# A change to a kernel

A Trainium2 kernel in Tile. Each change is traced through the code before it is run; then its result is given, and at the end why.

## The inputs

The reference program's inputs, by name, type and shape:

~~~text
x: float32 [4, 512, 512]
ctx_2048: float32 [4, 512, 512]
mask_Bx1xS2_ff0: float32 [4, 1, 512]
L0_attn_W_in: float32 [512, 1536]
L0_attn_b_in: float32 [1536]
L0_attn_W_out: float32 [512, 512]
L0_attn_b_out: float32 [512]
L0_attn_gamma: float32 [512]
L0_attn_beta: float32 [512]
L0_ffn_W_q: float32 [512, 128]
L0_ffn_keys: float32 [2, 64, 64]
L0_ffn_down_embed: float32 [1024, 512]
L0_ffn_up_embed: float32 [1024, 512]
L0_ffn_gate_w: float32 [512, 2048]
L0_ffn_up_w: float32 [512, 2048]
L0_ffn_down_w: float32 [2048, 512]
~~~

## The kernel

This version passes the check below. Lines that stand in the diff are not repeated here, as marked.

~~~python
from contextlib import ExitStack
import numpy as np
import concourse.bass as bass
import concourse.tile as tile
from concourse import mybir
from concourse.masks import make_identity
from concourse._compat import with_exitstack
F32 = mybir.dt.float32
FPR = mybir.dt.float32r
BF = mybir.dt.bfloat16
I32 = mybir.dt.int32
U32 = mybir.dt.uint32
AF = mybir.ActivationFunctionType
ALU = mybir.AluOpType
AX = mybir.AxisListType
TC = dict(schedule_with_timeline_sim=True)
B, S, D = 4, 512, 512
P = 128
NT = S // P
KC = D // P
FF = 2048
NPAIR = FF // 256
NKEY = 64
TOPK = 8
# ... lines 25 to 31 stand in the diff
def kernel_body(
    ctx: ExitStack,
    tc: tile.TileContext,
    x: bass.AP,
    ctx_in: bass.AP,
    mask: bass.AP,
    w_in: bass.AP,
    b_in: bass.AP,
    w_out: bass.AP,
    b_out: bass.AP,
    gamma: bass.AP,
    beta: bass.AP,
    w_q: bass.AP,
    keys: bass.AP,
    table: bass.AP,
    gate_w: bass.AP,
    up_w: bass.AP,
    down_w: bass.AP,
    trig: bass.AP,
    out: bass.AP,
):
    nc = tc.nc
    ve, sc, gp, pe = nc.vector, nc.scalar, nc.gpsimd, nc.tensor
    def pool(name, bufs, **kw):
        return ctx.enter_context(tc.tile_pool(name=name, bufs=bufs, **kw))
    const = pool("const", 1)
    xp = pool("xp", 1)
    wm = pool("wm", 12)
    ot = pool("ot", 11)
    raw = pool("raw", 2)
    xtp = pool("xtp", 4)
    xh = pool("xh", 4)
# ... lines 64 to 70 stand in the diff
    psA = pool("psA", 4, space=bass.MemoryType.PSUM)
    psB = pool("psB", 2, space=bass.MemoryType.PSUM)
    psC = pool("psC", 2, space=bass.MemoryType.PSUM)
    cnt = [0]
    def T(pl, shape, dt=F32, tag="t"):
        cnt[0] += 1
        import sys
        fr = sys._getframe(1)
        if fr.f_code.co_name in ("acc",):
            fr = fr.f_back
        loc = fr.f_locals
        lab = fr.f_code.co_name + "".join(f"_{k}{loc[k]}" for k in ("b", "p", "t", "f", "c", "kc", "pr") if isinstance(loc.get(k), int))
        return pl.tile(shape, dt, tag=tag, name=f"{lab}_{tag}{cnt[0]}")
    def acc(pl):
        return T(pl, [P, 512])
    X = [[T(xp, [P, D], F32, f"x{b}_{t}") for t in range(NT)] for b in range(B)]
    def load_x(b):
        for t in range(NT):
            nc.sync.dma_start(X[b][t], x[b, t * P : (t + 1) * P, :])
    w_in_r = w_in.rearrange("(k p) f -> p k f", p=P)
    w_out_r = w_out.rearrange("(h k p) f -> h p k f", h=2, p=P)
    def split(dst_hi, dst_lo, src, lo_eng):
        h = sc.copy(dst_hi, src)
        lo_eng.tensor_tensor(dst_lo, src, f32(dst_hi), ALU.subtract)
        return h
    load_x(0)
    in_raw = {}
    def load_in(c):
        r = T(ot, [P, KC, 256])
        nc.sync.dma_start(r, w_in_r[:, :, c * 256 : (c + 1) * 256])
        in_raw[c] = r
    load_in(2)
    gcol = T(const, [P, KC], F32, "gcol")
    bcol = T(const, [P, KC], F32, "bcol")
    qcol = T(const, [P, 12], F32, "qcol")
    with nc.allow_non_contiguous_dma(reason="small columns"):
        nc.scalar.dma_start(gcol, gamma.rearrange("(k p) -> p k", p=P))
        nc.scalar.dma_start(bcol, beta.rearrange("(k p) -> p k", p=P))
        nc.scalar.dma_start(qcol, b_in.rearrange("(k p) -> p k", p=P))
    load_in(3)
    load_in(4)
    load_in(5)
    load_x(1)
    trg = T(ot, [P, 2, S])
    nc.sync.dma_start(trg, trig.rearrange("p (c s) -> p c s", c=2))
    load_in(0)
# ... lines 117 to 122 stand in the diff
    ident = T(const, [P, P], F32, "ident")
    make_identity(nc, ident)
    identb = T(const, [P, P], BF, "identb")
    gp.tensor_copy(identb, ident)
    mhalf = T(const, [P, 8], F32, "mhalf")
    gp.memset(mhalf, -0.5)
    ones = T(const, [P, P], F32, "ones")
    gp.memset(ones, 1.0)
    iota8 = T(const, [P, TOPK], F32, "iota8")
    for m in range(TOPK):
        gp.memset(iota8[:, m : m + 1], float(m))
    amx = T(const, [P, B * NT], F32, "amx")
    amc = T(const, [P, 2 * B], F32, "amc")
    sc_col = T(const, [P, 8], F32, "sccol")
    WI = {}
    def split_in(c, eng):
        h, l = T(wm, [P, KC, 256], FPR), T(wm, [P, KC, 256], FPR)
        split(h, l, in_raw[c], eng)
        WI[c] = (h, l)
    def w_in_chunk(c):
        h, l = WI[c // 2]
        cs = slice((c % 2) * P, (c % 2 + 1) * P)
        return [(h[:, k, cs], l[:, k, cs]) for k in range(KC)]
    oh, ol = [None] * KC, [None] * KC
    gates = {}
    def gate(inst, key):
        if key in gates:
            tc.add_manual_dep(
                getattr(inst, "ins", inst),
                gates[key],
                mybir.DependencyInfo(mybir.DependencyClass.NoSync, mybir.DependencyReason.DATA),
                reason="slots",
            )
    def mark(inst, key):
        gates[key] = getattr(inst, "ins", inst).name
    def load_wout():
        for h2 in range(2):
            r = T(raw, [P, 2, 512])
            nc.sync.dma_start(r, w_out_r[h2])
            h, l = T(ot, [P, 2, 512], FPR), T(ot, [P, 2, 512], FPR)
            gate(split(h, l, r, gp), "kv1")
            for j in range(2):
                oh[2 * h2 + j] = h[:, j, :]
                ol[2 * h2 + j] = l[:, j, :]
    def mm3(ps, triples, start=True, stop=True):
        n = len(triples)
        last = None
        for i, (lh, ll, rh, rl) in enumerate(triples):
            pe.matmul(ps, lh, rh, start=start and i == 0, stop=False)
            pe.matmul(ps, lh, rl, start=False, stop=False)
            last = pe.matmul(ps, ll, rh, start=False, stop=stop and i == n - 1)
        return last
    def stats(mv, src):
        st = T(sm, [P, 6], F32, "st")
        ve.bn_stats(st, src)
        ve.bn_aggr(mv, st)
    def rstd(rs, var, n):
# ... lines 180 to 222 stand in the diff
        xn = ln_state[b][2]
        ps = acc(psC)
        for t in range(NT):
            pe.transpose(ps[:, t * P : (t + 1) * P], xn[t][:, kc * P : (kc + 1) * P], ident)
        v = T(vp, [P, S])
        sc.activation(v, ps, AF.Identity, bias=bcol[:, kc : kc + 1], scale=gcol[:, kc : kc + 1])
        sc.copy(XTh[b][:, kc, :], v)
        ve.tensor_tensor(XTl[b][:, kc, :], v, f32(XTh[b][:, kc, :]), ALU.subtract)
    KV = {}
    def kv_chunk(b, w, c):
        ps = acc(psA)
        ch = 4 * (w + 1) + c
        wc = w_in_chunk(ch)
        last = mm3(
            ps, [(wc[k][0], wc[k][1], XTh[b][:, k, :], XTl[b][:, k, :]) for k in range(KC)]
        )
        if c % 2 == 0:
            KV[b, w, c // 2] = T(ot, [P, 2, S])
        bias = qcol[:, ch : ch + 1]
        last = sc.activation(KV[b, w, c // 2][:, c % 2, :], ps, AF.Identity, bias=bias)
        q = T(yt, [P, S])
        sc.activation(q, ps, AF.Square, bias=bias)
        if c == 0:
            KV[b, w] = q
        else:
# ... lines 248 to 254 stand in the diff
                pe.matmul(
                    pss[:, w * NT + t : w * NT + t + 1],
                    KV[b, w][:, t * P : (t + 1) * P],
                    ones[:, 0:1],
                    start=True,
                    stop=True,
                )
        ss = T(sm, [P, 8], F32, "ss")
# ... lines 263 to 268 stand in the diff
        ve.tensor_tensor(
            dg,
            ident.unsqueeze(1).broadcast_to([P, NT, P]),
            r4.unsqueeze(2).broadcast_to([P, NT, P]),
            ALU.mult,
# ... lines 274 to 296 stand in the diff
        ve.tensor_scalar(am[:, 0:2], am[:, 0:2], 0.25, 0.5, ALU.mult, ALU.add)
        ve.tensor_scalar(am[:, 2:4], am[:, 2:4], 0.5, 0.5, ALU.mult, ALU.add)
        Acol[b] = am
    YT = {}
    def q_chunk(b, c):
        ps = acc(psB)
        wc = w_in_chunk(c)
        mm3(ps, [(wc[k][0], wc[k][1], XTh[b][:, k, :], XTl[b][:, k, :]) for k in range(KC)])
        y = T(yq, [P, S])
        ve.tensor_scalar(y, ps, qcol[:, c : c + 1], Acol[b][:, c : c + 1], ALU.add, ALU.mult)
        h, l = T(yt, [P, S], FPR), T(yt, [P, S], FPR)
        sc.copy(h, y)
        i = gp.tensor_tensor(l, y, f32(h), ALU.subtract)
        YT.setdefault(b, []).append((h, l))
        return i
    OP = {}
    def out_mm(b, t, ks):
        if t not in OP:
            OP[t] = acc(psA)
        cs = slice(t * P, (t + 1) * P)
        mm3(
            OP[t],
            [(YT[b][k][0][:, cs], YT[b][k][1][:, cs], oh[k], ol[k]) for k in ks],
# ... lines 320 to 338 stand in the diff
        ve.reciprocal(m1, m1)
# ... lines 340 to 352 stand in the diff
        i = sc.activation(y, src, AF.Copy, scale=sc_col[:, col : col + 1])
        m = T(xh, [P, 512])
        sc.activation(m, y, AF.Copy, scale=float(2.0**20))
        mi = m.bitcast(I32)
        ve.tensor_scalar(mi, mi, 0x7F800000, 0x00400000, ALU.bitwise_and, ALU.bitwise_or)
        ve.scalar_tensor_tensor(y, m, 1.5 * 2.0**14, y, ALU.max, ALU.add)
# ... lines 359 to 381 stand in the diff
            nc.sync.dma_start(mk, mask[b].broadcast_to([P, D]))
            CQ[b, "m"] = mk
# ... lines 384 to 425 stand in the diff
                [
                    (h[:, k, fs], l[:, k, fs], XTh[b][:, k, :], XTl[b][:, k, :])
                    for k in range(KC)
                ],
            )
            pss.append(ps)
        s = T(vp, [P, S])
        sc.activation(s, pss[0], AF.Silu)
        hh = T(yq, [P, S])
        ve.tensor_tensor(hh, s, pss[1], ALU.mult)
        h, l = T(yt, [P, S], FPR), T(yt, [P, S], FPR)
        sc.copy(h, hh)
        ve.tensor_tensor(l, hh, f32(h), ALU.subtract)
# ... lines 439 to 445 stand in the diff
            cs = slice(t * P, (t + 1) * P)
            mm3(
                ACCS[b][t],
                [(hl[0][:, cs], hl[1][:, cs], wh[:, j, :], wl[:, j, :])],
# ... lines 450 to 480 stand in the diff
            v8 = lambda tl, c: tl[:, c : c + 64].rearrange("p (a k) -> p a k", k=8)
            v16 = lambda tl: tl[:, 0:128].rearrange("p (a t k) -> p a t k", t=2, k=8)
            R[p] = dict(
                m8=v16(fb),
                i8=v16(ub),
                s8=v8(fb, 128),
                e=v8(fb, 192),
                uf=v8(fb, 256),
                xf=v8(fb, 320),
                sel=(v8(fb, 384), v8(fb, 448)),
                pk=v8(ub, 128),
                u=v8(ub, 192),
            )
        r = R[p]
        ps = acc(psC)
        for tt in range(4):
            T8 = half * 4 + tt
            for t in range(2):
                z = Z[p + 2 * t].rearrange("p j h -> p (j h)")
                pe.matmul(
                    ps[:, (tt * 2 + t) * 64 : (tt * 2 + t + 1) * 64],
                    z[:, T8 * P : (T8 + 1) * P],
                    keyT[:, t, :],
                    start=True,
                    stop=True,
                )
        s = T(vp, [P, 4, 2, 64])
        sc.copy(s, ps.rearrange("p (a t k) -> p a t k", a=4, t=2))
        for tt in range(4):
            T8 = half * 4 + tt
            for t in range(2):
                ve.max(r["m8"][:, T8, t, :], s[:, tt, t, :])
                ve.max_index(r["i8"][:, T8, t, :], r["m8"][:, T8, t, :], s[:, tt, t, :])
    def route_topk(p, half):
        r = R[p]
        al = T(xh, [P, 4, 8, 8])
        for tt in range(4):
            T8 = half * 4 + tt
            ve.tensor_tensor(
                al[:, tt],
                r["m8"][:, T8, 0, :].unsqueeze(2).broadcast_to([P, 8, 8]),
                r["m8"][:, T8, 1, :].unsqueeze(1).broadcast_to([P, 8, 8]),
                ALU.add,
            )
            flat = al[:, tt].rearrange("p a b -> p (a b)")
            ve.max(r["s8"][:, T8, :], flat)
            ve.max_index(r["pk"][:, T8, :], r["s8"][:, T8, :], flat)
    def route_finish(p):
        r = R[p]
        s8 = r["s8"]
        ix, sel = r["e"], r["sel"]
        for t, (op, a) in enumerate(((ALU.logical_shift_right, 3), (ALU.bitwise_and, 7))):
            u, uf, xf, so = r["u"], r["uf"], r["xf"], r["sel"][t]
            ve.tensor_scalar(u, r["pk"], a, None, op)
            ve.tensor_copy(uf, u)
            ve.tensor_copy(xf, r["i8"][:, :, t, :])
            oh8 = T(xh, [P, 8, 8, 8])
            ve.tensor_tensor(
                oh8.rearrange("p a k m -> p (a k) m"),
                uf.rearrange("p a k -> p (a k)").unsqueeze(2).broadcast_to([P, 64, 8]),
                iota8.unsqueeze(1).broadcast_to([P, 64, 8]),
                ALU.is_equal,
            )
            ve.tensor_tensor(oh8, oh8, xf.unsqueeze(2).broadcast_to([P, 8, 8, 8]), ALU.mult)
            ve.tensor_reduce(so, oh8, AX.X, ALU.add)
        ve.scalar_tensor_tensor(ix, sel[0], float(NKEY), sel[1], ALU.mult, ALU.add)
        idx = T(const, [P, 8, 8], U32, f"idx_{p}")
        ve.tensor_copy(idx, ix)
        near, far = r["uf"], r["xf"]
        ve.tensor_scalar(near, ix, float(NEXP - 1), None, ALU.is_lt)
        e = r["sel"][0]
        ve.tensor_tensor(e, s8, s8[:, :, 0:1].broadcast_to([P, 8, 8]), ALU.subtract)
        sc.activation(e, e, AF.Exp)
        sm8 = T(sm, [P, 8], F32, "sm8")
        ve.tensor_reduce(sm8, e, AX.X, ALU.add)
        ve.reciprocal(sm8, sm8)
        w = T(const, [P, 8, 9], F32, f"w_{p}")
        ve.tensor_tensor(e, e, sm8.unsqueeze(2).broadcast_to([P, 8, 8]), ALU.mult)
        ve.tensor_tensor(w[:, :, 0:8], e, near, ALU.mult)
        ve.tensor_tensor(far, e, w[:, :, 0:8], ALU.subtract)
        ve.tensor_reduce(w[:, :, 8:9], far, AX.X, ALU.add)
        R[p] = (w, idx)
    EX = {}
    G = []
    LAST = {}
    def load_last():
        g = T(ot, [P, 2 * D])
        nc.sync.dma_start(g, table[NEXP - 1 : NEXP, :].broadcast_to([P, 2 * D]))
        LAST["g"] = g
    def make_gather():
        for _ in range(6):
            g = T(ot, [P, 2 * D])
            gate(gp.memset(g, 0.0), "q3")
            G.append(g)
    def expert_gather(b, t, k):
        _, idx = R[b // 2]
        i = (b % 2) * 4 + t
        n = EX.get("n", 0)
        EX["n"] = n + 1
        g = G[n % 6]
        gp.indirect_dma_start(
            out=g,
            out_offset=None,
            in_=table,
            in_offset=bass.IndirectOffsetOnAxis(ap=idx[:, i, k : k + 1], axis=0),
            bounds_check=NEXP - 2,
# ... lines 587 to 740 stand in the diff
    "mask_Bx1xS2_ff0",
    "L0_attn_W_in",
    "L0_attn_b_in",
    "L0_attn_W_out",
    "L0_attn_b_out",
    "L0_attn_gamma",
    "L0_attn_beta",
    "L0_ffn_W_q",
    "L0_ffn_keys",
    "table",
    "L0_ffn_gate_w",
    "L0_ffn_up_w",
    "L0_ffn_down_w",
    "trig",
]
_OUTS = [((4, 512, 512), "float32")]
def _layout(inputs):
    a = {k: np.asarray(v) for k, v in inputs.items()}
    rot = D // 2
    perm = np.concatenate([np.arange(0, rot, 2), np.arange(1, rot, 2), np.arange(rot, D)])
    cols = np.concatenate([perm, D + perm, 2 * D + perm])
    a["L0_attn_W_in"] = a["L0_attn_W_in"][:, cols]
    a["L0_attn_b_in"] = a["L0_attn_b_in"][cols]
    a["L0_attn_W_out"] = a["L0_attn_W_out"][perm, :]
    a["table"] = np.concatenate([a.pop("L0_ffn_down_embed"), a.pop("L0_ffn_up_embed")], axis=1)
    inv = np.float32(1) / np.power(10000.0, np.arange(0, rot, 2) / rot).astype(np.float32)
    ang = (np.arange(S, dtype=np.float32)[:, None] * inv[None, :]).astype(np.float64)
    a["trig"] = np.concatenate([np.cos(2 * ang).T, np.sin(2 * ang).T], axis=1).astype(np.float32)
    return a
def kernel(**inputs):
    import concourse.bacc as _bacc
    import concourse.tile as _tile
    from concourse.bass_utils import run_bass_kernel_spmd as _run
    data = _layout(inputs)
    nc = _bacc.Bacc("TRN2", target_bir_lowering=False, num_devices=1)
    arrays, args = {}, []
    for name in _INS:
        a = np.ascontiguousarray(data[name])
        arrays[f"in_{name}_dram"] = a
        args.append(
            nc.dram_tensor(
                f"in_{name}_dram", a.shape, mybir.dt.from_np(a.dtype), kind="ExternalInput"
            ).ap()
        )
    for i, (shape, dtype) in enumerate(_OUTS):
        args.append(
            nc.dram_tensor(
                f"out_{i}_dram", shape, mybir.dt.from_np(np.dtype(dtype)), kind="ExternalOutput"
            ).ap()
        )
    with _tile.TileContext(nc, **TC) as tc:
        kernel_body(tc, *args)
    r = _run(nc, [arrays], core_ids=[0])
    return r.results[0]["out_0_dram"]
~~~

## The check

Each version is built for the chip and then run in the instruction-level simulator with its race detector on. The run must end, and the outputs must be finite and agree with the reference within bounds. A version can fail by a data race, a semaphore race, a deadlock, NaN or inf, wrong values, a read of memory that it has not written, or a refusal by the build. The simulator fills memory that was never written with NaN and refuses most reads of bytes that still belong to an earlier tile. Tile gives a tile its slot at its first write; tiles of one tag take their slots in the order in which the code first writes them, while other ready work may be reordered; a deadlock over slots is found when the kernel is built. The race detector takes semaphore waits and drains, with what follows from them, as order. Queue order serves between TensorE's matmuls and transposes, except in the row-tile case below; on another engine it does not order a compute instruction's write after an earlier compute instruction's read, whatever the distance. It also counts as data races, when nothing orders them, two engines on one PSUM bank and 32-partition quadrant, reads included; two matmuls from different row tiles of one tiling mode into one bank and quadrant; and two Pool instructions in which different Q7 cores both read or both write the same 16 partitions, the cores being counted from each operand's start partition. A wait on an engine's compute instruction covers its earlier compute instructions. Most reads of SBUF or PSUM bytes last written under another tensor's name are refused, padding included.

## Change 1, to the kernel above

~~~diff
--- before.py
+++ after.py
@@ -25,7 +25,7 @@
 NEXP = 1024
 LN_EPS = 1e-5
 FP8_MAX = 448.0
-HP = 150
+HP = 0
 def f32(ap):
     return ap.bitcast(F32)
 @with_exitstack
@@ -64,7 +64,7 @@
     vp = pool("vp", 2)
     yq = pool("yq", 2)
     qb = pool("qb", 2)
-    qt = pool("qt", 2)
+    qt = pool("qt", 1)
     yt = pool("yt", 8)
     bm = pool("bm", 1)
     sm = pool("sm", 3)
@@ -117,6 +117,8 @@
     load_in(1)
     bo = T(bm, [P, D])
     nc.sync.dma_start(bo, b_out.rearrange("(o f) -> o f", o=1).broadcast_to([P, D]))
+    wq = T(const, [P, KC, P], F32, "wq")
+    nc.sync.dma_start(wq, w_q.rearrange("(k p) f -> p k f", p=P))
     keyT = T(const, [P, 2, NKEY], F32, "keyT")
     for h in range(2):
         nc.sync.dma_start(keyT[h * 64 : (h + 1) * 64], keys.rearrange("t d k -> d t k"))
@@ -180,43 +182,38 @@
         v = T(sm, [P, n], F32, f"vpe{n}")
         ve.tensor_scalar(v, var, LN_EPS, None, ALU.add)
         gp.tensor_tensor(rs, v, mhalf[:, 0:n], ALU.pow)
-    def layernorm(dst, src):
+    LN = {}
+    def ln_a(key, src):
         mv = T(sm, [P, 2], F32, "mv")
         stats(mv, src)
         rs = T(sm, [P, 1], F32, "rs")
         rstd(rs, mv[:, 1:2], 1)
+        LN[key] = (mv, rs)
+    def ln_b(key, dst, src):
+        mv, rs = LN.pop(key)
         ve.tensor_scalar(dst, src, mv[:, 0:1], rs, ALU.subtract, ALU.mult)
-    def transpose_split(tiles, dst_hi, dst_lo, col):
-        for i, src in enumerate(tiles):
-            ps = acc(psC)
-            for kc in range(KC):
-                pe.transpose(ps[:, kc * P : (kc + 1) * P], src[:, kc * P : (kc + 1) * P], ident)
-            c0 = (col + i) * P
-            psv = ps.rearrange("p (k c) -> p k c", k=KC)
-            sc.copy(dst_hi[:, :, c0 : c0 + P], psv)
-            ve.tensor_tensor(
-                dst_lo[:, :, c0 : c0 + P], psv, f32(dst_hi[:, :, c0 : c0 + P]), ALU.subtract
-            )
     XTh, XTl = [None] * B, [None] * B
     ln_state = {}
-    def ln1_tile(b, t):
-        if t == 0:
+    def ln1_a(b, ts):
+        if b not in ln_state:
             ln_state[b] = (
                 T(sm, [P, NT, 2], F32, "mv4"),
                 T(sm, [P, NT], F32, "rs4"),
                 [T(xh, [P, D]) for _ in range(NT)],
             )
         mv, rs, xn = ln_state[b]
-        stats(mv[:, t, :], X[b][t])
-        if t % 2 == 1:
-            rstd(rs[:, t - 1 : t + 1], mv[:, t - 1 : t + 1, 1], 2)
-            for u in (t - 1, t):
-                ve.tensor_scalar(
-                    xn[u], X[b][u], mv[:, u, 0:1], rs[:, u : u + 1], ALU.subtract, ALU.mult
-                )
-    def ln1_bias(b):
-        for t in range(NT):
-            gp.tensor_tensor(X[b][t], X[b][t], bo, ALU.add)
+        for t in ts:
+            stats(mv[:, t, :], X[b][t])
+        t0, n = ts[0], len(ts)
+        rstd(rs[:, t0 : t0 + n], mv[:, t0 : t0 + n, 1], n)
+    def ln1_b(b, ts):
+        mv, rs, xn = ln_state[b]
+        for t in ts:
+            ve.tensor_scalar(
+                xn[t], X[b][t], mv[:, t, 0:1], rs[:, t : t + 1], ALU.subtract, ALU.mult
+            )
+    def ln1_bias(b, t):
+        gp.tensor_tensor(X[b][t], X[b][t], bo, ALU.add)
     def ln1_transpose(b, kc):
         if kc == 0:
             XTh[b], XTl[b] = T(xtp, [P, KC, S], FPR), T(xtp, [P, KC, S], FPR)
@@ -248,7 +245,8 @@
             gp.tensor_tensor(KV[b, w], KV[b, w], q, ALU.add)
         return last
     Acol = {}
-    def a_chain(b):
+    CH = {}
+    def chain_a(b):
         pss = acc(psC)
         for w in range(2):
             for t in range(NT):
@@ -263,6 +261,9 @@
         ve.tensor_copy(ss, pss[:, 0:8])
         rr = T(sm, [P, 8], F32, "rr")
         gp.tensor_tensor(rr, ss, mhalf, ALU.pow)
+        CH[b] = rr
+    def chain_b(b):
+        rr = CH[b]
         r4 = T(sm, [P, NT], F32, "r4")
         ve.tensor_tensor(r4, rr[:, 0:NT], rr[:, NT : 2 * NT], ALU.mult)
         dg = T(yq, [P, NT, P])
@@ -274,23 +275,31 @@
         )
         psr = acc(psC)
         pe.matmul(psr, ones, dg.rearrange("p t c -> p (t c)"), start=True, stop=True)
-        rb = psr.unsqueeze(1).broadcast_to([P, 2, S])
+        CH[b] = psr
+    def chain_c(b):
+        rb = CH[b].unsqueeze(1).broadcast_to([P, 2, S])
         K0, K2, V0, V2 = KV[b, 0, 0], KV[b, 0, 1], KV[b, 1, 0], KV[b, 1, 1]
-        am = T(sm, [P, 8], F32, "am")
         ve.tensor_tensor(K0, K0, rb, ALU.mult)
         xc = T(ot, [P, 2, S])
         gp.tensor_tensor(xc[:, 0, :], K0[:, 0, :], V0[:, 1, :], ALU.mult)
         gp.tensor_tensor(xc[:, 1, :], K0[:, 1, :], V0[:, 0, :], ALU.mult)
         gp.tensor_tensor(xc[:, 0, :], xc[:, 0, :], xc[:, 1, :], ALU.add)
         ve.tensor_tensor(K2, K2, rb, ALU.mult)
-        def ttr(o, i0, i1, a):
-            ve.tensor_tensor_reduce(o, i0, i1, 1.0, 0.0, ALU.mult, ALU.add, am[:, a : a + 1])
+        CH[b] = (xc, T(sm, [P, 8], F32, "am"))
+    def ttr(b, o, i0, i1, a):
+        am = CH[b][1]
+        ve.tensor_tensor_reduce(o, i0, i1, 1.0, 0.0, ALU.mult, ALU.add, am[:, a : a + 1])
+    def chain_d(b):
+        K0, K2, V2 = KV[b, 0, 0], KV[b, 0, 1], KV[b, 1, 1]
         for j in range(2):
-            ttr(V2[:, j, :], K2[:, j, :], V2[:, j, :], 2 + j)
-        ttr(V0, K0, V0, 4)
+            ttr(b, V2[:, j, :], K2[:, j, :], V2[:, j, :], 2 + j)
+    def chain_e(b):
+        xc, am = CH[b]
+        K0, V0 = KV[b, 0, 0], KV[b, 1, 0]
+        ttr(b, V0, K0, V0, 4)
         ve.tensor_tensor(V0[:, 0, :], V0[:, 0, :], V0[:, 1, :], ALU.subtract)
-        ttr(V0[:, 0, :], V0[:, 0, :], trg[:, 0, :], 5)
-        ttr(xc[:, 0, :], xc[:, 0, :], trg[:, 1, :], 6)
+        ttr(b, V0[:, 0, :], V0[:, 0, :], trg[:, 0, :], 5)
+        ttr(b, xc[:, 0, :], xc[:, 0, :], trg[:, 1, :], 6)
         ve.tensor_tensor(am[:, 5:6], am[:, 5:6], am[:, 6:7], ALU.subtract)
         ve.tensor_tensor(am[:, 0:1], am[:, 4:5], am[:, 5:6], ALU.add)
         ve.tensor_tensor(am[:, 1:2], am[:, 4:5], am[:, 5:6], ALU.subtract)
@@ -320,19 +329,26 @@
             start=ks[0] == 0,
             stop=ks[-1] == KC - 1,
         )
-    def out_fin(b, t):
+    def out_a(b, t):
         ps = OP.pop(t)
         xt = X[b][t]
         ve.scalar_tensor_tensor(xt, xt, 2.0, ps, ALU.mult, ALU.add)
-        layernorm(xt, xt)
+        ln_a((b, t), xt)
+    def out_b(b, t):
+        xt = X[b][t]
+        ln_b((b, t), xt, xt)
         ve.tensor_reduce(
             amx[:, b * NT + t : b * NT + t + 1], xt, AX.X, ALU.max, apply_absolute_value=True
         )
-    def global_max(col_dst, src, bias):
+    GM = {}
+    def gmax_a(src):
         m = T(sm, [P, 1], F32, "gm")
         ve.tensor_reduce(m, src, AX.X, ALU.max)
         ps = acc(psC)
         pe.transpose(ps[0:1, 0:P], m, ident)
+        GM["p"] = ps
+    def gmax_b():
+        ps = GM["p"]
         m1 = T(sm, [1, 1], F32, "gm1")
         ve.tensor_reduce(m1, ps[0:1, 0:P], AX.X, ALU.max)
         ve.tensor_scalar(m1, m1, 1e-12, None, ALU.max)
@@ -340,13 +356,11 @@
         ve.tensor_scalar(m1, m1, FP8_MAX, None, ALU.mult)
         ps2 = acc(psC)
         pe.matmul(ps2[:, 0:1], ones[0:1, :], m1, start=True, stop=True)
-        ve.tensor_copy(sc_col[:, col_dst : col_dst + 1], ps2[:, 0:1])
+        GM["q"] = ps2
+    def gmax_c(c):
+        ve.tensor_copy(sc_col[:, c : c + 1], GM["q"][:, 0:1])
         ve.tensor_scalar(
-            sc_col[:, col_dst + 1 : col_dst + 2],
-            sc_col[:, col_dst : col_dst + 1],
-            float(2.0**20),
-            None,
-            ALU.mult,
+            sc_col[:, c + 1 : c + 2], sc_col[:, c : c + 1], float(2.0**20), None, ALU.mult
         )
     def quantize(dst, src, col):
         y = T(yq, [P, 512])
@@ -359,23 +373,22 @@
         ve.scalar_tensor_tensor(dst, m, 1.5 * 2.0**14, y, ALU.max, ALU.subtract, reverse1=True)
         return i
     ctx_r = ctx_in.rearrange("b (k p) f -> b p k f", p=P)
-    def ctx_amax(b):
-        for h in range(2):
-            r = T(raw, [P, 2, 512])
-            nc.sync.dma_start(r, ctx_r[b, :, 2 * h : 2 * h + 2, :])
-            ve.tensor_reduce(
-                amc[:, 2 * b + h : 2 * b + h + 1], r, AX.XY, ALU.max, apply_absolute_value=True
-            )
+    def ctx_amax(b, h):
+        r = T(raw, [P, 2, 512])
+        nc.sync.dma_start(r, ctx_r[b, :, 2 * h : 2 * h + 2, :])
+        ve.tensor_reduce(
+            amc[:, 2 * b + h : 2 * b + h + 1], r, AX.XY, ALU.max, apply_absolute_value=True
+        )
     CQ = {}
-    def ctx_quant(b):
-        cq = T(ot, [P, KC, 512], BF)
-        for h in range(2):
-            r = T(raw, [P, 2, 512])
-            nc.sync.dma_start(r, ctx_r[b, :, 2 * h : 2 * h + 2, :])
-            for j in range(2):
-                gate(quantize(cq[:, 2 * h + j, :], r[:, j, :], 2), "kv3")
-        CQ[b] = cq
-    def cross_tile(b, t, first):
+    def ctx_quant(b, k):
+        if k == 0:
+            CQ[b] = T(ot, [P, KC, 512], BF)
+        if k % 2 == 0:
+            CQ["r"] = T(raw, [P, 2, 512])
+            nc.sync.dma_start(CQ["r"], ctx_r[b, :, k : k + 2, :])
+        gate(quantize(CQ[b][:, k, :], CQ["r"][:, k % 2, :], 2), "kv3")
+    CT = {}
+    def c_quant(b, t):
         xt = X[b][t]
         if t == 0:
             mk = T(bm, [P, D])
@@ -384,42 +397,70 @@
         q = T(qb, [P, D], BF)
         quantize(q, xt, 0)
         gp.tensor_tensor(xt, xt, CQ[b, "m"], ALU.add)
+        CT[b, t] = q
+    def c_mm(b, t, pool=None):
+        xt = X[b][t]
+        q = CT.pop((b, t))
         pst = T(psC, [P, KC, P], BF)
         for k in range(KC):
             pe.transpose(pst[:, k, :], q[:, k * P : (k + 1) * P], identb)
         qT = T(qt, [P, KC, P], BF)
         sc.copy(qT, pst)
-        ps = acc(psB if first else psC)
+        ps = acc(pool or psC)
         for k in range(KC):
             pe.matmul(ps, qT[:, k, :], CQ[b][:, k, :], start=k == 0, stop=k == KC - 1)
         ve.scalar_tensor_tensor(xt, ps, sc_col[:, 4:5], xt, ALU.mult, ALU.add)
-        layernorm(xt, xt)
-    def x2t_tile(b, t):
+        ln_a((b, t), xt)
+    def c_norm(b, t):
+        ln_b((b, t), X[b][t], X[b][t])
+    def x2_transpose(b, t, build, q, pool=None):
+        src = X[b][t]
+        ps = acc(pool or psC)
+        for kc in range(KC):
+            pe.transpose(ps[:, kc * P : (kc + 1) * P], src[:, kc * P : (kc + 1) * P], ident)
+        psv = ps.rearrange("p (k c) -> p k c", k=KC)
+        if build:
+            if t == 0:
+                XTh[b], XTl[b] = T(xtp, [P, KC, S], FPR), T(xtp, [P, KC, S], FPR)
+            cs = slice(t * P, (t + 1) * P)
+            hi = XTh[b][:, :, cs]
+            sc.copy(hi, psv)
+            ve.tensor_tensor(XTl[b][:, :, cs], psv, f32(hi), ALU.subtract)
+        if q:
+            xf = T(vp, [P, KC, P])
+            sc.copy(xf, psv)
+            query(b, t, xf)
+    Z = {}
+    def query(b, t, xf):
+        ps = acc(psC)
+        for k in range(KC):
+            pe.matmul(ps[:, 0:P], wq[:, k, :], xf[:, k, :], start=k == 0, stop=k == KC - 1)
         if t == 0:
-            XTh[b], XTl[b] = T(xtp, [P, KC, S], FPR), T(xtp, [P, KC, S], FPR)
-        transpose_split([X[b][t]], XTh[b], XTl[b], t)
+            Z[b] = T(ot, [P, S, 2])
+            gp.memset(Z[b], 0.0)
+        for h in range(2):
+            hs = slice(h * 64, (h + 1) * 64)
+            sc.copy(Z[b][hs, t * P : (t + 1) * P, h], ps[hs, 0:P])
     gate_r = gate_w.rearrange("(k p) f -> p k f", p=P)
     up_r = up_w.rearrange("(k p) f -> p k f", p=P)
     down_r = down_w.rearrange("(f p) d -> p f d", p=P)
     WP = {}
-    def load_pair(key, pr):
-        tiles = []
+    def load_w(key, pr, w):
         fs = slice(pr * 256, (pr + 1) * 256)
-        for src in (gate_r[:, :, fs], up_r[:, :, fs], down_r[:, 2 * pr : 2 * pr + 2, :]):
-            shp = [P] + [int(s) for s in src.shape[1:]]
-            r = T(raw, shp)
-            nc.sync.dma_start(r, src)
-            h, l = T(wm, shp, FPR), T(wm, shp, FPR)
-            gate(split(h, l, r, gp), "kv3")
-            tiles.append((h, l))
-        WP[key, pr] = tiles
+        src = (gate_r[:, :, fs], up_r[:, :, fs], down_r[:, 2 * pr : 2 * pr + 2, :])[w]
+        shp = [P] + [int(v) for v in src.shape[1:]]
+        r = T(raw, shp)
+        nc.sync.dma_start(r, src)
+        h, l = T(wm, shp, FPR), T(wm, shp, FPR)
+        gate(split(h, l, r, gp), "kv3")
+        WP[key, pr, w] = (h, l)
     ACCS = {}
     def mlp_gu(b, f):
         pr, j = f // 2, f % 2
         fs = slice(j * P, (j + 1) * P)
         pss = []
         for w in range(2):
-            h, l = WP[b, pr][w]
+            h, l = WP[b, pr, w]
             ps = acc(psB)
             mm3(
                 ps,
@@ -439,7 +480,7 @@
         return h, l
     def mlp_down(b, f, hl):
         pr, j = f // 2, f % 2
-        wh, wl = WP[b, pr][2]
+        wh, wl = WP[b, pr, 2]
         if f == 0:
             ACCS[b] = [acc(psA) for _ in range(NT)]
         for t in range(NT):
@@ -450,31 +491,15 @@
                 start=f == 0,
                 stop=f == 2 * NPAIR - 1,
             )
-    def final_tile(b, t):
-        xt = X[b][t]
-        ve.tensor_tensor(xt, xt, ACCS[b][t], ALU.add)
+    def final_add(b, t):
+        ve.tensor_tensor(X[b][t], X[b][t], ACCS[b][t], ALU.add)
+    def final_a(b, t):
+        ln_a((b, t), X[b][t])
+    def final_b(b, t):
         o = T(xh, [P, D])
-        layernorm(o, xt)
+        ln_b((b, t), o, X[b][t])
         nc.sync.dma_start(out[b, t * P : (t + 1) * P, :], o)
-    WQ = {}
-    Z = {}
     R = {}
-    def load_wq():
-        r = T(raw, [P, KC, P])
-        nc.sync.dma_start(r, w_q.rearrange("(k p) f -> p k f", p=P))
-        h, l = T(yt, [P, KC, P], FPR), T(yt, [P, KC, P], FPR)
-        split(h, l, r, gp)
-        WQ["w"] = (h, l)
-    def query(b):
-        h, l = WQ["w"]
-        ps = acc(psC)
-        mm3(ps, [(h[:, k, :], l[:, k, :], XTh[b][:, k, :], XTl[b][:, k, :]) for k in range(KC)])
-        z = T(ot, [P, S, 2])
-        gp.memset(z, 0.0)
-        for h in range(2):
-            hs = slice(h * 64, (h + 1) * 64)
-            sc.copy(z[hs, :, h], ps[hs, :])
-        Z[b] = z
     def route_scores(p, half):
         if half == 0:
             fb, ub = T(xh, [P, 512]), T(xh, [P, 512], U32)
@@ -587,154 +612,212 @@
             oob_is_err=False,
         )
         EX[b, t, k] = g
-    def expert_group(b, t, gi):
+    def expert_dots(b, t, gi):
         w = R[b // 2][0]
         i = (b % 2) * 4 + t
         EX[b, t, 8] = LAST["g"]
         dots = T(sm, [P, 3], F32, "dots")
-        xt = X[b][t]
-        ks = range(3 * gi, 3 * gi + 3)
-        for j, k in enumerate(ks):
+        for j in range(3):
+            k = 3 * gi + j
             g = EX[b, t, k]
-            junk = EX["junk"] if k == 8 else g[:, 0:D]
+            junk = T(vp, [P, D]) if k == 8 else g[:, 0:D]
             ve.tensor_tensor_reduce(
-                junk, xt, g[:, 0:D], 1.0, 0.0, ALU.mult, ALU.add, dots[:, j : j + 1]
+                junk, X[b][t], g[:, 0:D], 1.0, 0.0, ALU.mult, ALU.add, dots[:, j : j + 1]
             )
         ew = T(sm, [P, 3], F32, "ew")
         sc.activation(ew, dots, AF.Silu)
-        ve.tensor_tensor(ew, ew, w[:, i, 3 * gi : 3 * gi + 3], ALU.mult)
+        gp.tensor_tensor(ew, ew, w[:, i, 3 * gi : 3 * gi + 3], ALU.mult)
+        EX[b, t, "w"] = ew
+    def expert_axpy(b, t, gi):
+        ew = EX[b, t, "w"]
+        xt = X[b][t]
         if gi == 0:
             EX["acc"] = T(xh, [P, D])
         a = EX["acc"]
-        for j, k in enumerate(ks):
-            src = xt if k == 0 else a
-            dst = xt if k == 8 else a
+        for j in range(3):
+            k = 3 * gi + j
             ve.scalar_tensor_tensor(
-                dst, EX[b, t, k][:, D:], ew[:, j : j + 1], src, ALU.mult, ALU.add
-            )
-    def expert_junk(b, t):
-        EX["junk"] = T(vp, [P, D])
+                xt if k == 8 else a,
+                EX[b, t, k][:, D:],
+                ew[:, j : j + 1],
+                xt if k == 0 else a,
+                ALU.mult,
+                ALU.add,
+            )
     split_in(2, ve)
-    for t in range(NT):
-        ln1_tile(0, t)
+    ln1_a(0, [0, 1])
+    ln1_a(0, [2, 3])
+    ln1_b(0, [0, 1, 2, 3])
     for kc in range(KC):
         ln1_transpose(0, kc)
     split_in(3, ve)
     split_in(4, gp)
     split_in(5, gp)
     gp.tensor_scalar(bo, bo, 0.5, None, ALU.mult)
+    def do(side, i):
+        for fn, *args in side.get(i, []):
+            fn(*args)
     def kv(b, side):
         for i in range(8):
             last = kv_chunk(b, i // 4, i % 4)
-            if i < len(side):
-                side[i]()
+            do(side, i)
         mark(last, f"kv{b}")
-        a_chain(b)
-    def qout(b, side):
-        ln1_bias(b)
+    def qout(b, side, oside):
         for c in range(NT):
             i = q_chunk(b, c)
+            do(side, c)
         mark(i, f"q{b}")
         for t in range(NT):
             out_mm(b, t, range(0, KC - 1))
-            if t < len(side):
-                side[t]()
+            do(oside, t)
         for t in range(NT):
             out_mm(b, t, range(KC - 1, KC))
-            out_fin(b, t)
-    ln = lambda b: [lambda t=t: ln1_tile(b, t) for t in range(NT)]
-    xt_ = lambda b: [lambda k=k: ln1_transpose(b, k) for k in range(KC)]
-    kv(0, ln(1) + xt_(1))
+            out_a(b, t)
+            if t > 0:
+                out_b(b, t - 1)
+            do(oside, NT + t)
+        out_b(b, NT - 1)
+    def merge(*ds):
+        r = {}
+        for d in ds:
+            for k, v in d.items():
+                r.setdefault(k, []).extend(v)
+        return r
+    def ln_side(b, i0):
+        return {
+            i0: [(ln1_a, b, [0, 1])],
+            i0 + 1: [(ln1_a, b, [2, 3])],
+            i0 + 2: [(ln1_b, b, [0, 1])],
+            i0 + 3: [(ln1_b, b, [2, 3])],
+        }
+    def xt_side(b, i0):
+        return {i0 + k: [(ln1_transpose, b, k)] for k in range(KC)}
+    def bias_side(b, i0):
+        return {i0 + t: [(ln1_bias, b, t)] for t in range(NT)}
+    chain = lambda b: {
+        0: [(chain_a, b)],
+        1: [(chain_b, b)],
+        2: [(chain_c, b)],
+        3: [(chain_d, b)],
+        4: [(chain_e, b)],
+    }
+    chain_q = lambda b: {k: v for k, v in chain(b).items() if k < 4}
+    chain_o = lambda b: {0: [(chain_e, b)]}
+    cq = lambda b, i0: {i0 + k: [(ctx_quant, b, k)] for k in range(KC)}
+    kv(0, merge(ln_side(1, 0), xt_side(1, 4)))
     split_in(0, ve)
     split_in(1, ve)
     load_x(2)
     load_x(3)
-    kv(1, ln(2))
+    kv(1, merge(chain(0), ln_side(2, 4), bias_side(0, 4)))
     load_wout()
-    for b in range(B):
-        ctx_amax(b)
     load_last()
-    global_max(2, amc, 0)
-    qout(0, xt_(2))
-    kv(2, ln(3))
-    qout(1, xt_(3))
-    kv(3, [])
-    qout(2, [])
-    ctx_quant(0)
-    qout(3, [])
+    qout(0, chain_q(1), merge(chain_o(1), xt_side(2, 0)))
+    kv(2, merge(ln_side(3, 0), bias_side(1, 4), {i: [(ctx_amax, i // 2, i % 2)] for i in range(8)}))
+    qout(1, chain_q(2), merge(chain_o(2), xt_side(3, 0)))
+    kv(3, merge(bias_side(2, 0), bias_side(3, 4), {2: [(gmax_a, amc)], 3: [(gmax_b,)], 4: [(gmax_c, 2)]}))
+    qout(2, chain_q(3), merge(chain_o(3), cq(0, 0)))
+    qout(3, {0: [(load_w, 0, 0, 0)], 1: [(load_w, 0, 0, 1)], 2: [(load_w, 0, 0, 2)]}, {})
     make_gather()
-    ctx_quant(2)
-    load_pair(0, 0)
-    global_max(0, amx, 0)
+    gmax_a(amx)
+    gmax_b()
+    gmax_c(0)
     cc = sc_col[:, 4:5]
     ve.tensor_tensor(cc, sc_col[:, 0:1], sc_col[:, 2:3], ALU.mult)
     ve.reciprocal(cc, cc)
-    for t in range(NT):
-        cross_tile(0, t, True)
-        x2t_tile(0, t)
+    for i in range(NT + 2):
+        if i < NT:
+            c_quant(0, i)
+        if 0 < i <= NT:
+            c_mm(0, i - 1, psA)
+        if i > 1:
+            c_norm(0, i - 2)
+            x2_transpose(0, i - 2, True, False, psB)
     def experts(b):
+        grp = [(t, gi) for t in range(NT) for gi in range(3)]
+        def gat(i):
+            if i < len(grp):
+                t, gi = grp[i]
+                for k in range(3 * gi, min(8, 3 * gi + 3)):
+                    expert_gather(b, t, k)
+        todo = [(0.0, lambda: (gat(0), gat(1)))]
+        for i, (t, gi) in enumerate(grp):
+            todo.append((2.2, lambda t=t, gi=gi: expert_dots(b, t, gi)))
+            todo.append((1.9, lambda i=i, t=t, gi=gi: (expert_axpy(b, t, gi), gat(i + 2))))
+        return todo
+    def cross(b, build):
         todo = []
-        def gat(t, gi):
-            for k in range(3 * gi, min(8, 3 * gi + 3)):
-                expert_gather(b, t, k)
-        grp = [(t, gi) for t in range(NT) for gi in range(3)]
-        for i, (t, gi) in enumerate(grp):
-            def step(i=i, t=t, gi=gi):
-                if i == 0:
-                    gat(*grp[0])
-                if i + 1 < len(grp):
-                    gat(*grp[i + 1])
-                if gi == 2:
-                    expert_junk(b, t)
-                expert_group(b, t, gi)
-            todo.append(step)
+        for i in range(NT + 5):
+            if i < NT:
+                todo.append((1.55, lambda i=i: ctx_quant(b, i)))
+            if 3 <= i < NT + 3:
+                todo.append((1.55, lambda i=i: c_quant(b, i - 3)))
+            if 4 <= i < NT + 4:
+                todo.append((1.4, lambda i=i: c_mm(b, i - 4)))
+            if 5 <= i:
+                todo.append(
+                    (1.0, lambda i=i: (c_norm(b, i - 5), x2_transpose(b, i - 5, build, True)))
+                )
         return todo
-    def cross(b):
-        return [lambda t=t: cross_tile(b, t, False) for t in range(NT)]
-    def x2t(b):
-        return [lambda t=t: x2t_tile(b, t) for t in range(NT)]
     def routing(p):
         return [
-            lambda: query(p),
-            lambda: query(p + 2),
-            lambda: route_scores(p, 0),
-            lambda: route_scores(p, 1),
-            lambda: route_topk(p, 0),
-            lambda: route_topk(p, 1),
-            lambda: route_finish(p),
+            (1.5, lambda: route_scores(p, 0)),
+            (1.5, lambda: route_scores(p, 1)),
+            (1.5, lambda: route_topk(p, 0)),
+            (1.5, lambda: route_topk(p, 1)),
+            (5.0, lambda: route_finish(p)),
         ]
-    inter = lambda a, b: [y for x in zip(a, b) for y in x]
+    xt2 = lambda b: [(0.65, lambda t=t: x2_transpose(b, t, True, False)) for t in range(NT)]
+    q0 = [(0.0, lambda t=t: x2_transpose(0, t, False, True)) for t in range(NT)]
+    order = [0, 2, 1, 3]
     background = {
-        0: [load_wq] + inter(cross(2), x2t(2)) + routing(0)
-        + [lambda: ctx_quant(1)] + inter(cross(1), x2t(1)) + experts(0),
-        1: [lambda: ctx_quant(3)] + inter(cross(3), x2t(3)) + [load_wq] + routing(1) + experts(1),
-        3: x2t(2) + experts(3),
-        2: experts(2),
+        0: q0 + cross(2, True) + routing(0) + experts(0) + cross(1, False),
+        2: xt2(1) + cross(3, False) + routing(1) + experts(2),
+        1: xt2(3) + experts(1),
+        3: experts(3),
     }
-    order = [0, 1, 3, 2]
-    steps = [(b, pr) for b in order for pr in range(NPAIR)]
-    for b in order:
+    steps = [(b, pr, w) for b in order for pr in range(NPAIR) for w in range(3)]
+    loaded = 3
+    for bi, b in enumerate(order):
         todo = background[b]
-        n = len(todo)
-        done = 0
+        if bi > 0:
+            pb = order[bi - 1]
+            fin = []
+            for t in range(NT):
+                final_add(pb, t)
+                fin.append((0.8, lambda t=t: final_a(pb, t)))
+                if t > 0:
+                    fin.append((0.4, lambda t=t: final_b(pb, t - 1)))
+            fin.append((0.4, lambda: final_b(pb, NT - 1)))
+            todo = fin + todo
+        total = sum(c for c, _ in todo)
+        spent = 0.0
+        pos = 0
         prev = None
-        for f in range(2 * NPAIR):
-            if f % 2 == 0:
-                i = steps.index((b, f // 2)) + 1
-                if i < len(steps):
-                    load_pair(*steps[i])
+        nf = 2 * NPAIR
+        for f in range(nf):
+            n = loaded + (1 if f % 2 == 0 else 2)
+            while loaded < min(n, len(steps)):
+                load_w(*steps[loaded])
+                loaded += 1
             with tc.high_priority(offset=HP):
                 hl = mlp_gu(b, f)
             if prev is not None:
                 mlp_down(b, f - 1, prev)
             prev = hl
-            want = n * (f + 1) // (2 * NPAIR - 1)
-            while done < min(n, want):
-                todo[done]()
-                done += 1
-        mlp_down(b, 2 * NPAIR - 1, prev)
-        for t in range(NT):
-            final_tile(b, t)
+            want = total * (f + 1) / (nf - 1)
+            while pos < len(todo) and spent + todo[pos][0] * 0.5 <= want:
+                spent += todo[pos][0]
+                todo[pos][1]()
+                pos += 1
+        assert pos == len(todo)
+        mlp_down(b, nf - 1, prev)
+    for t in range(NT):
+        final_add(order[-1], t)
+        final_a(order[-1], t)
+        if t > 0:
+            final_b(order[-1], t - 1)
+    final_b(order[-1], NT - 1)
 _INS = [
     "x",
     "ctx_2048",
~~~

### Trace

1. Hunks in order.
 - `HP` 150 to 0.
 - `qt` 2 to 1 slots.
 - New const tile `wq` [128,4,128] F32.
 - Layernorm is split into `ln_a`/`ln_b` through dict `LN` (sm tags mv, rs). `ln1_tile` becomes `ln1_a`/`ln1_b` (xh). `ln1_bias` works per tile.
 - `a_chain` becomes `chain_a` to `chain_e` through `CH` (psC, yq, ot, sm).
 - `out_fin`, `global_max`, `ctx_amax`, `ctx_quant` and `cross_tile` are cut up (psC, raw, ot, qb, qt).
 - `x2_transpose` and `query` replace the split/query pair (psC, psB, vp, Z in ot).
 - `load_w` loads one weight at a time (raw, wm).
 - The final step is split; experts are split, with `ew` multiplied on Pool.
 - The driver has order 0,2,1,3, cost-weighted background steps and moved side work.

2. SBUF space: does `wq` still fit? Per partition: xp 16×2048 = 32768; wm 12×4096 = 49152; ot 11×4096 = 45056; raw 8192; xtp 4×8192 = 32768; xh 8192; vp 4096; yq 4096; qb 2048; qt 1024; yt 16384; bm 2048. The sum is 205824. Const tiles: ident 512, identb 256, ones 512, keyT 512, small columns padded to 32 bytes 320, idx 512, w 576, wq 2048, giving 5248. Sixteen sm tags, each 32 bytes, three slots: 1536. The total is 212608 against about 208 KiB, about 212,800. It fits with about 200 bytes over. The Trainium skill's SBUF page calls 208 KiB approximate, so this is a thin margin and stays a risk.

3. ot, 11 slots: is there a moment with 12 live? The start has chunks 2-5, `trg`, chunks 0,1 (7), and kv(0) adds four KV: 11. The splits of 2-5 precede kv(0), so four free. kv(1) holds trg, KV0×4, KV1×4 and `xc`: 10, once `split_in(0)` and `split_in(1)` have run. `chain_e(0)` at i=4 frees KV0 and xc. Then w_out×4, last, trg and KV1×4 make 10, and `chain_c(1)` makes 11. kv(2) starts after `chain_e(1)`. Batches 2 and 3 repeat 11. In qout(2), merged entry 0 runs `chain_e(3)` before `ctx_quant(0,0)`, so CQ[0] finds room. Gather tiles: last + CQ0 + 6 = 8 once w_out is done. The sixth memset waits for the final out matmuls, which do not need it. The peak later is last, 6 G, Z0, CQ2, Z2 = 10.

4. yt, 8 slots: `KV[b+1,0]` and `KV[b+1,1]` stay until `chain_a(b+1)`, now inside qout(b) at c=0. After `q_chunk(b,0)` four are held; `chain_a` drops two; four chunks then need 8. No later chunk stands between the holder and its release.

5. psC, 2 slots: `chain_b` leaves `psr` held until `chain_c`. Between them only q_chunk (psB) or kv_chunk (psA) runs. In kv(3) `gmax_a` holds one, `gmax_b` takes a second, and the first is read there. `c_mm` takes pst, copied to qT, then ps. `x2_transpose` plus `query` takes two. For psA, main `c_mm(...,psA)` follows all `out_a`. `final_add(pb,t)` for all t is emitted before the next batch's first `mlp_down`, so the four accumulators are free.

6. xh, 4 slots: xn(2) is written in kv(1) at i=6,7 and read in qout(0) by `xt_side`. Nothing between takes xh. xn(3) lives from kv(2) i=2 to qout(1), and `ctx_amax` in kv(2) uses only raw. The first quantize `m` is in qout(2). Routing has fb, ub and one of al/oh8. Experts hold one acc. qb: `c_quant(i)` comes before `c_mm(i-1)`, two live in two slots. qt with one slot only serialises: the copy waits for the previous four matmuls.

7. xtp: XT2 is built in qout(0)'s oside after all `q_chunk(0)`, and XT3 likewise after batch 1. XT0' takes XT2's slots after `q_chunk(2)`; XT2' takes XT3's. XT1' is built in batch 2's background after MLP 0. XT3' is built in batch 1's background after MLP 2. Each batch's build ends before its `mlp_gu`: `want` at f=15 is total×16/15, so the loop empties todo and the assert holds.

8. wm, 12 slots: `load_w(0,0,0..2)` in qout(3) needs 6. Chunks 2-5 (8 slots) are free after kv(3), and the gate is "kv3", already marked. In the MLP at f=0 `loaded` goes 3 to 4, at f=1 to 6, at f=2 to 7, at f=3 to 9. At even f the live set is the old down (2), the current pair (6) and the next gate (2): 10. At odd f it is 6+6 = 12, the old down having been last used in the previous trip. Raw: `CQ["r"]` spans two steps and holds one slot, loads use the other.

9. Data order: does bias corrupt the first layernorm? `bias_side(0,4)` is in kv(1), after `ln1_b(0)`. Batch 1's is in kv(2), and batches 2 and 3 in kv(3), after their `ln1_b`. `ln_side(3,0)` was in kv(2), so the order is right. `bo` is halved before kv(0), so `2*xt + ps` is unchanged. `amc` has all 8 columns after kv(2), and `gmax_c(2)` in kv(3) comes before quantize in qout(2). `LN.pop` always meets its key; at most two mv/rs are live in three slots.

10. Chain values: `xc` reads V0 in `chain_c` before `ttr(b, V0, K0, V0, 4)` overwrites it in `chain_e`. `am` columns 2,3 come from `chain_d` and 4-6 from `chain_e`, all before the final scaling lines. `Acol[b]` is set before `q_chunk(b)` in every batch.

11. Query: xf [feature, k, token] and `wq[:, k, :]` are both F32 with K=128, into 128 columns of one bank. Is Z complete? It is memset whole at t=0, then four token blocks are written per half. Routing(0) reads Z0, Z2, both built earlier in background 0. Routing(1) reads Z1 (end of background 0) and Z3 (background 2). Experts(1) reads R[0], experts(2) and (3) read R[1]; all exist.

12. PSUM readers: in `x2_transpose` with build and q, VectorE subtracts from `psv` while ScalarE copies `xf` from `psv`. The PSUM page in the Trainium skill counts read against read as a collision. Tile serialises any same-bank pair of two engines within a tensor, and both access the one tile `ps`, so they are ordered.

13. Gathers: groups have 3,3,2 entries over `G[n % 6]`. `gat(i+2)` is emitted after `expert_axpy(i)`, when only group i+1 is outstanding (at most 3), so six buffers suffice: group 3 takes G2,G3,G4, used by groups 0 and 1, both consumed. Skipped rows hold finite memset or earlier data with weight 0. The `ew` multiply on Pool is SBUF only, at partition 0, and Tile adds its waits. X[b] is transposed before experts(b) changes it, `xt2(1)` and `xt2(3)` included.

14. Weighing. No slot cycle, missing writer or stale operand was found. The remaining exposure is the SBUF margin of about 200 bytes. The riskiest new access is the double-engine read of `psv`, closed by the single tile `ps` with `sc.copy(xf, psv)` ordered against the subtract. The forecast is a pass, with a build refusal for space as the main alternative.

Verdict before the run: it passes the check (chance of passing: 82 in 100).

### Result

The version passed the check.

## Why change 1 passed

A near version read memory that it had not written, or went out of bounds:

~~~text
RuntimeError: Attempt to read data for sbuf tensor ctx_quant_b2_t512_2264 (id: 403) accessed memory that's potentially conflicting with
  - load_wout_t159_699 (line 83, id: 138)
~~~

From that version to this one:

~~~diff
--- before.py
+++ after.py
@@ -748,14 +748,14 @@
     def cross(b, build):
         todo = []
-        for i in range(NT + 3):
+        for i in range(NT + 5):
             if i < NT:
-                todo.append((1.55, lambda i=i: (ctx_quant(b, i))))
-            if 0 < i <= NT:
-                todo.append((1.55, lambda i=i: c_quant(b, i - 1)))
-            if 1 < i <= NT + 1:
-                todo.append((1.4, lambda i=i: c_mm(b, i - 2)))
-            if i > 2:
+                todo.append((1.55, lambda i=i: ctx_quant(b, i)))
+            if 3 <= i < NT + 3:
+                todo.append((1.55, lambda i=i: c_quant(b, i - 3)))
+            if 4 <= i < NT + 4:
+                todo.append((1.4, lambda i=i: c_mm(b, i - 4)))
+            if 5 <= i:
                 todo.append(
-                    (1.0, lambda i=i: (c_norm(b, i - 3), x2_transpose(b, i - 3, build, True)))
+                    (1.0, lambda i=i: (c_norm(b, i - 5), x2_transpose(b, i - 5, build, True)))
                 )
         return todo
~~~

The most fragile spot is the pipeline in `cross`. `c_mm(b, 0)` runs four matmuls on `CQ[b][:, k, :]` for k = 0 to 3, and each slice is written by its own `ctx_quant(b, k)`.

In the near version, trip i=2 issued `ctx_quant(b, 2)`, `c_quant(b, 1)` and then `c_mm(b, 0)`. The writer of slice 3 came only at i=3, so the k=3 matmul was emitted with no earlier writer to depend on. The `ot` slot still held bytes of a w_out tile. The message matches: it names `ctx_quant_b2_t512_2264` against `load_wout_t159_699`. It does not name the instruction; the k=3 matmul of `cross(2, True)` is the likely reader. Later token tiles of the near version came after slice 3.

Here `if 4 <= i < NT + 4` puts `c_mm(b, 0)` at i=4, one trip after `ctx_quant(b, 3)`. `range(NT + 5)` lets the last `c_norm` and transpose run at i=8. Batch 0 is safe separately: `cq(0, 0)` writes all four slices in `qout(2)`.

The rule comes from the message and the check: most reads of bytes last written under another tensor's name are refused. Tile draws dependencies only on accesses already traced.

The trace in hindsight. The outcome was right, but no step tested the decisive order. Step 6 used the offsets of `c_quant` and `c_mm` only to count `qb` slots. Step 3 counted `CQ2` as an `ot` tile without asking when its four slices are written. Step 14's "missing writer" claim therefore covers more than was traced, and it named the `psv` read as the riskiest access instead of `CQ[b]`. The recounted space total is 212608 bytes, about 200 below the limit of about 212,800; the successful build settles that doubt. Step 12's two readers also passed the race detector; a chip run is not run.

To carry over. When a software pipeline fills a tile slice by slice and a later stage reads all slices, check that the first trip of the reader is emitted after the last slice's writer, not only after the first.
